# A change to a kernel

A Trainium2 kernel in raw Bass. Each change is traced through the code before it is run; then its result is given, and at the end why.

## The inputs

From the reference program:

~~~python
kernel_name = 'mk_adj_preln_d1_adj_r2_0ad647'
_drawn_inputs = setup_inputs
def setup_inputs(seed: int=0):
    np.random.seed(seed)
    _w = jnp.asarray
    def _rec_inputs():
        import jax
        import jax.numpy as jnp
        _gk = jax.random.key(seed)
        x = 7.22e-05 + 1 * jax.random.normal(jax.random.fold_in(_gk, 1), (64, 128, 1024), jnp.float32)
        _a = jax.random.bernoulli(jax.random.fold_in(_gk, 2), 0.0625, (128, 128))
        _a = jnp.logical_or(_a, jnp.swapaxes(_a, -1, -2))
        _a = jnp.logical_or(_a, jnp.eye(128, dtype=bool))
        _af = _a.astype(jnp.float32)
        _af = _af * jax.random.uniform(jax.random.fold_in(_gk, 3), (128, 128), jnp.float32, 0.05, 0.27663)
        adj = _af
        return (x, adj)
    x, adj = _rec_inputs()
    def _L0_gnn_setup():
        import jax, jax.numpy as jnp
        import numpy as np
        N, B, T = (1024, 16, 128)
        key = jax.random.key(seed)
        k1, k2, k3, k4 = jax.random.split(key, 4)
        x = jax.random.normal(k1, (B, T, N), dtype=jnp.float32)
        weight = jax.random.normal(k2, (T, T), dtype=jnp.float32) * (1.0 / np.sqrt(T))
        bias = jax.random.normal(k3, (T,), dtype=jnp.float32) * 0.01
        u = jax.random.uniform(k4, (N * N, 2), dtype=jnp.float32, minval=1e-06, maxval=1.0 - 1e-06)
        gumbel = -jnp.log(-jnp.log(u))
        return {'x': x, 'weight': weight, 'bias': bias, 'gumbel': gumbel}
    _L0_gnn_all = _L0_gnn_setup()
    _L0_gnn_in = {k: v for k, v in _L0_gnn_all.items() if k in ('bias', 'gumbel')}
    del _L0_gnn_all
    return {'x': x, 'adj': adj, 'L0_gnn_bias': _L0_gnn_in['bias'], 'L0_gnn_gumbel': _L0_gnn_in['gumbel']}
def setup_inputs(seed=0):
    import zlib
    import numpy as np
    out = dict(_drawn_inputs(seed))
    spreads = {}
    factors = {'L0_gnn_bias': 8.0, 'L0_gnn_gumbel': 12.466}
    for name, (base, spread) in spreads.items():
        noise = np.random.default_rng([zlib.crc32(name.encode()), seed]).standard_normal(out[name].shape)
        drawn = base * np.exp(spread * noise) if base else spread * noise
        out[name] = jnp.asarray(drawn.astype(out[name].dtype))
    for name, factor in factors.items():
        out[name] = (out[name] * factor).astype(out[name].dtype)
    return out
~~~

## The kernel

This version passes the check below. Parts that the changes do not touch are left out, as marked.

~~~python
from contextlib import ExitStack
import concourse.bass as bass
from concourse import mybir
FP32 = mybir.dt.float32
BF16 = mybir.dt.bfloat16
FP16 = mybir.dt.float16
# ... lines 7 to 13 stand in the diff
    HALF = 512
    QUARTER = 256
    PAIRS = B // 2
    EPS = 1e-5
    GROUP = 4
    ROUNDS = PAIRS // GROUP
    KEPT = 2 * ROUNDS
    XPAIRS = 8
    FOURS = XPAIRS // 2
    HPAIRS = 4
    LATE = 2
    QUADS = PAIRS // 2
    SPILLED = [0, 2] + list(range(GROUP, PAIRS - GROUP, GROUP))
    AHEAD = [1, 3]
    LATE_PAIRS = [PAIRS - 2, PAIRS - 1]
    ORDER = (LATE_PAIRS + AHEAD + SPILLED
# ... lines 30 to 37 left out
    HSLOTS = 3
    XSLOTS = 3
    RING = 3
    gum = gumbel.rearrange("(c p d) k -> c p (d k)", c=C, p=128)
    bias_col = bias.rearrange("(p a) -> p a", a=1)
    ctx = ExitStack()
    with ctx:
        def sb(name, shape, dt=FP32):
            return ctx.enter_context(nc.sbuf_tensor(name, shape, dt))
        def sem(name):
            return ctx.enter_context(nc.semaphore(name))
        ident = sb("ident", [128, 128])
        identb = sb("identb", [128, 128], BF16)
        identh = sb("identh", [128, 128], FP16)
        ones = sb("ones", [128, 128])
        w_sb = sb("w_sb", [128, T])
        bias_sb = sb("bias_sb", [128, 1])
# ... lines 55 to 60 left out
        node = sb("node", [128, 10, C])
        dmax = sb("dmax", [128, 4])
        main = sb("main", [128, 27136])
        bmem = sb("bmem", [128, 49 * HALF])
        def view(tile, at, size):
# ... lines 66 to 71 stand in the diff
        kept = view(bmem, 0, KEPT * N).rearrange("p (k n) -> p k n", k=KEPT)
        above = view(bmem, 0, C * N).rearrange("p (c n) -> p c n", c=C)
        graph = above
        adj = view(main, 4 * N, 4 * N).bitcast(BF16).rearrange("p (c n) -> p c n", c=C)
        nmask = view(main, 8 * N, 4 * N).bitcast(BF16).rearrange("p (c n) -> p c n", c=C)
        GSLOTS = 4
        gin = view(bmem, 16 * N + HALF, GSLOTS * 2 * N).rearrange("p (s n k) -> p s n k", s=GSLOTS, k=2)
        right = view(main, 12 * N, 2 * N).bitcast(FP16)
        KC = C // 2
        FROM = [max(i + 1, KC) for i in range(C)]
# ... lines 82 to 87 left out
        ring = view(main, 19 * N, RING * N).rearrange("p (s k n) -> p s k n", s=RING, k=4)
        u_keep = view(main, 22 * N, 7 * QUARTER)
        v_keep = view(main, 22 * N + 7 * QUARTER, 7 * QUARTER)
        first_two = view(main, 22 * N + 14 * QUARTER, HALF)
        both = view(main, 22 * N + 16 * QUARTER, QUARTER)
        spill = nc.dram_tensor("spill", [KEPT // 2, 128, 2 * N], FP32)
        ps = ctx.enter_context(nc.psum_tensor("ps", [128, 8, HALF], FP32))
        def bank(k, n=1):
            return ps[:, k:k + n, :].rearrange("p k n -> p (k n)")
# ... lines 97 to 114 left out
        def quarters(tile):
            return {(i, j): tile[:, i, QUARTER * j:QUARTER * (j + 1)] for i in range(2) for j in range(2)}
        def a_block(quad, i, j):
            return factor[:, quad % 2, 2 * i:2 * i + 2, HALF * j:HALF * (j + 1)]
# ... lines 119 to 124 stand in the diff
        def piece(slot, b):
            if b == 3:
                return ps[:, ZBANK, QUARTER * ON_Y[slot]:QUARTER * ON_Y[slot] + QUARTER]
            return ps[:, (YBANK if ON_Y[slot] else XBANK) + b, :]
        def done(quad, slot, b):
            return 28 * quad + 4 * slot + b + 1
        def result(quad, i, j):
            at = (2 * quad + i) % XSLOTS
            return xres[:, at, :, HALF * j:HALF * (j + 1)]
        def twice(piece_):
            return piece_.unsqueeze(1).to_broadcast([128, 2, QUARTER])
        small = bank(7)[:, 0:24].rearrange("p (k c b) -> p k c b", k=2, c=3)
        s_const = sem("s_const")
        s_in = sem("s_in")
        s_x = [sem(f"s_x{k}") for k in range(XPAIRS)]
        SINGLE = 3
        s_x_first = [sem(f"s_x_first{k}") for k in range(SINGLE)]
# ... lines 142 to 157 left out
        s_dve = sem("s_dve")
# ... lines 159 to 171 left out
        s_tr = sem("s_tr")
        s_sym = sem("s_sym")
        s_nm = sem("s_nm")
# ... lines 175 to 180 stand in the diff
        s_csq = sem("s_csq")
        s_lsq = sem("s_lsq")
        s_mask = sem("s_mask")
# ... lines 184 to 187 left out
        s_bits = sem("s_bits")
        s_scaled = sem("s_scaled")
        s_inner = sem("s_inner")
        s_spill = [sem(f"s_spill{k}") for k in range(KEPT // 2)]
        s_back = sem("s_back")
        s_res = [sem(f"s_res{k}") for k in range(XSLOTS)]
# ... lines 194 to 199 left out
        s_prod = sem("s_prod")
        s_zero = sem("s_zero")
        s_ycopy = sem("s_ycopy")
        s_ukeep = sem("s_ukeep")
        s_vkeep = sem("s_vkeep")
        s_first2 = sem("s_first2")
        s_fin = sem("s_fin")
        s_g22 = sem("s_g22")
# ... lines 208 to 213 stand in the diff
            if not isinstance(value, int) or value > 0:
                eng.wait_ge(s, value)
        def rounds_to_last(eng, count, body):
# ... lines 217 to 224 left out
        def blk(j):
            return slice(128 * j, 128 * j + 128)
        def half(j):
            return slice(HALF * j, HALF * j + HALF)
        def squares(i, c0, c1):
            return bank((0, 2, 6, 4, 0, 2, 4, 0)[i], 2)[:, c0:c1]
        def first_col(i):
            return 0 if i < KC else 128 * i
        def turned(i):
            return ps[:, 6 + i % 2, :].bitcast(FP16)
        PSUM3 = (6, 2, 4)
        def chunks(quad):
            if quad + 1 not in WEIGHED:
                return ()
# ... lines 239 to 246 stand in the diff
                             ).then_inc(s_spill[g], 16)
            for p in range(PAIRS):
                if p >= XPAIRS:
                    sp.wait_ge(s_h, 2 * (p - XPAIRS) + 2)
# ... lines 251 to 256 stand in the diff
            def load_gumbel(i):
                sp.dma_start(gin[:, i % GSLOTS, :, :].rearrange("p n k -> p (n k)"), gum[i, :, :]
                             ).then_inc(s_g[i % GSLOTS], 16)
# ... lines 260 to 264 left out
            for i in range(GSLOTS, C):
                sp.wait_ge(s_above, i - GSLOTS + 1)
# ... lines 267 to 269 left out
            def load_h(j):
                if j >= HSLOTS:
                    sp.wait_ge(s_chunk, 2 * (j - HSLOTS) + 2)
                sp.dma_start(hbuf[:, j % HSLOTS, :], x[STREAM[j], :, :]).then_inc(s_hload[j % HSLOTS], 16)
            def load_res(i):
                if i >= XSLOTS:
                    sp.wait_ge(s_st[i % XSLOTS], 16 * (i // XSLOTS))
# ... lines 277 to 282 stand in the diff
                    sp.wait_ge(s_low, 16 * quad + 16)
                else:
                    sp.wait_ge(s_pool, 8 * quad + 8)
                sp.dma_start(out[2 * ORDER[i]:2 * ORDER[i] + 2, :, :].rearrange("b t n -> t b n"),
                             xres[:, i % XSLOTS, :, :]).then_inc(s_st[i % XSLOTS], 16)
            sp.wait_ge(s_sum, 2)
# ... lines 289 to 297 stand in the diff
                        g = 2 * (quad + 1 - LOADED[0]) + k
                        sp.wait_ge(s_spill[g], 16)
                        sp.dma_start(factor[:, (quad + 1) % 2, 2 * k:2 * k + 2, :].rearrange("p b n -> p (b n)"),
                                     spill[g, :, :]).then_inc(s_back, 16)
                if quad:
                    store(2 * quad - 2)
# ... lines 304 to 306 left out
                if quad:
                    store(2 * quad - 1)
                    load_res(2 * quad + 1)
                for m in range(3):
                    j = 4 * turn + 3 + m
                    if quad + 1 in WEIGHED and j < len(STREAM):
                        load_h(j)
# ... lines 314 to 322 stand in the diff
            pool.memset(eps_sb[:, :], EPS / 4).then_inc(s_const, 1)
            pool.memset(hsum[:, :], 0.0).then_inc(s_const, 1)
            pool.wait_ge(s_const, 3)
            pool.affine_select(out=ident[:, :], in_=ones[:, :], compare_op=ALU.is_equal, fill=0.0, base=0,
                               pattern=[[-1, 128]], channel_multiplier=1).then_inc(s_const, 1)
            pool.wait_ge(s_const, 4)
            pool.tensor_copy(identb[:, :], ident[:, :]).then_inc(s_const, 1)
            pool.tensor_copy(identh[:, :], ident[:, :]).then_inc(s_const, 1)
            def add_even(r):
                for k in range(XPAIRS):
                    pair = r * XPAIRS + k
                    pool.wait_ge(s_h, pair * 2 + 1)
                    wait(pool, s_even, pair)
                    pool.tensor_tensor(hsum[:, :], hsum[:, :], h1[:, k % HPAIRS, 0, :], ALU.add).then_inc(s_even, 1)
            rounds(pool, PAIRS // XPAIRS, add_even)
# ... lines 338 to 343 left out
            for i in range(1, C - 3):
                pool.wait_ge(s_edge, i + 1)
                if i > 1:
# ... lines 347 to 354 stand in the diff
            def finish_here(quad, j):
                y = result(quad, 0, j)
                n = 8 * quad + 4 * j
# ... lines 358 to 360 left out
                pool.tensor_tensor(both, first_two[:, 0:QUARTER], first_two[:, QUARTER:HALF], ALU.add
                                   ).then_inc(s_pool, 1)
                pool.wait_ge(s_fin, 8 * quad + 4 * j + 4)
                add(y[:, 0, 0:QUARTER], first_two[:, 0:QUARTER], n)
# ... lines 365 to 370 stand in the diff
        @block.scalar
        def _(act):
            act.wait_ge(s_const, 2)
            act.activation(dmax[:, 3:4], eps_sb[:, :], ACT.Sqrt)
            def std(g, turn, b0=0, b1=4):
# ... lines 376 to 386 stand in the diff
            def first(r):
                start = isinstance(r, int) and r == 0
                end = isinstance(r, int) and r > 0
                for g in range(FOURS):
                    four = r * FOURS + g
                    if g or not start:
                        relu((2 * g - 2) % XPAIRS, r * XPAIRS + 2 * g - 2, four - 1)
                    if end and g == FOURS - 1:
                        std(g, four, 0, 2)
                    else:
                        std(g, four)
                    if g or not start:
                        relu((2 * g - 1) % XPAIRS, r * XPAIRS + 2 * g - 1, four - 1)
# ... lines 400 to 405 left out
            def keep(g, b):
                n = g * 2 + b
                act.wait_ge(s_hw, n + 1)
# ... lines 409 to 416 stand in the diff
                act.activation(wide[:, half(f)], hsum[:, half(f)], ACT.Square, scale=1.0 / B).then_inc(s_sq, 1)
            def keep_late(n, first_bank):
                act.wait_ge(s_late_hw, n + 1)
                act.activation(factor[:, 0, n, :], bank(first_bank, 2), ACT.Copy).then_inc(s_late, 1)
            keep_late(0, 2)
            act.wait_ge(s_guard, 1)
            act.activation(node[:, 1, :], node[:, 0, :], ACT.Sqrt).then_inc(s_root, 1)
            keep_late(1, 4)
            keep_late(2, 0)
            def relu_of(j):
                at, n = j % HSLOTS, STREAM[j]
# ... lines 428 to 435 stand in the diff
                if i:
                    act.wait_ge(s_cnt, i)
                act.activation(hsum[:, :], nmask[:, i, :], ACT.Copy, accum_out=node[:, 6, i:i + 1]
# ... lines 439 to 441 left out
            def square_right(i):
                if i < C - 1:
                    act.wait_ge(s_right, i + 1)
                act.activation(squares(i, first_col(i), N), squares(i, first_col(i), N), ACT.Square).then_inc(s_csq, 1)
            def square_left(i, j0, j1):
                act.wait_ge(s_left, i - KC + 1)
                act.activation(squares(i, 128 * j0, 128 * j1), turned(i)[:, 128 * j0:128 * j1], ACT.Square
                               ).then_inc(s_lsq, 1)
            for i in range(C):
                act.wait_ge(s_com, i + 1)
                if i < C - 1:
                    act.activation(right[:, RIGHT[i]:RIGHT[i + 1]], squares(i, 128 * FROM[i], N), ACT.Copy
                                   ).then_inc(s_right, 1)
                if i == C - 1:
                    square_left(i, 0, KC)
                    square_left(i, KC, i)
# ... lines 458 to 463 stand in the diff
                if bias:
                    act.activation(to[:, 0:QUARTER], from_[:, 0:QUARTER], ACT.Identity, bias=bias_sb[:, :])
                    act.activation(to[:, QUARTER:HALF], from_[:, QUARTER:HALF], ACT.Copy).then_inc(s, 1)
                else:
                    act.activation(to, from_, ACT.Copy).then_inc(s, 1)
# ... lines 469 to 479 left out
            for f in range(2):
                act.wait_ge(s_rep, 3 + f)
                act.activation(columns[:, half(f)], ps[:, 1 + f, :], ACT.Copy).then_inc(s_repc, 1)
            weigh(0, AFTER)
            def copy_y(quad, b):
                act.wait_ge(s_prod, done(quad, 0, b))
# ... lines 486 to 492 left out
            def keep_first_two(quad, slot, before):
                act.wait_ge(s_prod, done(quad, slot, 0))
                if before > 0:
                    act.wait_ge(s_pool, before)
                source = piece(slot, 0)
                act.activation(first_two[:, 0:QUARTER], source[:, 0:QUARTER], ACT.Identity, bias=bias_sb[:, :]
                               ).then_inc(s_first2, 1)
                act.activation(first_two[:, QUARTER:HALF], source[:, QUARTER:HALF], ACT.Copy).then_inc(s_first2, 1)
            def keep_bank(quad, slot, b, to, before, s):
                act.wait_ge(s_prod, done(quad, slot, b))
                if b == 0 and before > 0:
                    act.wait_ge(s_low, before)
                width = QUARTER if b == 3 else HALF
                move(to[:, HALF * b:HALF * b + width], piece(slot, b), b == 0, s)
            for quad in range(QUADS):
# ... lines 508 to 513 left out
                for b in range(4):
                    keep_bank(quad, 2, b, u_keep, 16 * quad, s_ukeep)
                    weigh(quad, (2, b))
                for b in range(4):
                    keep_bank(quad, 3, b, v_keep, 16 * quad - 8, s_vkeep)
                    weigh(quad, (3, b))
                weigh(quad, (4, 1))
                weigh(quad, (5, 1))
                keep_first_two(quad, 5, 8 * quad + 4)
                weigh(quad, (6, 1))
# ... lines 524 to 530 stand in the diff
            def aggregate(g, b0=0, b1=4):
                for b in range(b0, b1):
                    last = dve.bn_aggr(mv[:, g % 2, b, :], stats[:, g % 2, b, :])
                last.then_inc(s_mv, 1)
            def invert(g, turn, b0=0, b1=4):
                half, _, _, inv, *_ = rows(g, b0, b1)
                dve.wait_ge(s_std, turn + 1)
                dve.reciprocal(inv, half).then_inc(s_inv, 1)
            def quotient(g, turn, b0=0, b1=4):
                _, quot, _, inv, _, var = rows(g, b0, b1)
# ... lines 541 to 552 left out
            def set_rstd(g, turn, b0=0, b1=4):
                dve.wait_ge(s_newton, turn + 1)
                _, _, std_, again, *_ = rows(g, b0, b1)
                dve.reciprocal(rstd[:, batches(turn, b0, b1)], std_).then_inc(s_rstd, 1)
                dve.reciprocal(again, std_).then_inc(s_rstd, 1)
            def set_shift(g, turn, b0=0, b1=4):
                _, _, _, again, mean, _ = rows(g, b0, b1)
                dve.wait_ge(s_rstd, turn * 2 + 2)
                dve.scalar_tensor_tensor(out=shift[:, batches(turn, b0, b1)], in0=mean, scalar=-1.0, in1=again,
                                         op0=ALU.mult, op1=ALU.mult).then_inc(s_row, 1)
            def whole_chain(g, turn, b0=0, b1=4):
                invert(g, turn, b0, b1)
                quotient(g, turn, b0, b1)
                newton(g, turn, b0, b1)
                set_rstd(g, turn, b0, b1)
                set_shift(g, turn, b0, b1)
            def first(r):
                start = isinstance(r, int) and r == 0
                end = isinstance(r, int) and r > 0
# ... lines 572 to 578 stand in the diff
                            dve.wait_ge(s_x[k] if b else s_x_first[k], 16)
                        elif f == b == 0:
                            dve.wait_ge(s_x[k], (r + 1) * 16)
                        return dve.bn_stats(stats[:, g % 2, c // 2, 6 * f:6 * f + 6], xin[:, k, b, half(f)])
                    if at_once:
                        dve.wait_ge(s_bn, four)
                        aggregate(g - 1)
                        long_step(0)
                        whole_chain(g - 1, four - 1)
                        for c in range(1, 7):
                            if end and g == FOURS - 1 and c == 4:
                                dve.wait_ge(s_bn, four + 1)
# ... lines 591 to 597 left out
                    else:
                        long_step(0)
                        if before:
                            dve.wait_ge(s_bn, four)
# ... lines 602 to 626 left out
            def step(ins):
                chain[0] += 1
                ins.then_inc(s_dve, 1)
                dve.wait_ge(s_dve, chain[0])
# ... lines 631 to 648 left out
            dve.wait_ge(s_even, PAIRS)
            for f in range(2):
                dve.wait_ge(s_last_half if f == 0 else s_odd, PAIRS if f else 1)
                dve.tensor_tensor(hsum[:, half(f)], ps[:, f, :], hsum[:, half(f)], ALU.add).then_inc(s_sum, 1)
# ... lines 653 to 655 left out
            dve.tensor_scalar(node[:, 0, :], ps[:, 6, 0:C], 1e-24, None, ALU.max).then_inc(s_guard, 1)
            inverse_root(1, 1.0 / B)
            diagonal()
            for f in range(2):
                dve.wait_ge(s_rep, f + 1)
                dve.tensor_tensor(hsum[:, half(f)], ps[:, 6 + f, :], hsum[:, half(f)], ALU.mult).then_inc(s_unit, 1)
# ... lines 662 to 669 left out
            def outer_sums(quad):
                a11, a21, a22 = (a_block(quad, i, j) for i, j in ((0, 0), (1, 0), (1, 1)))
                ready(quad, True, 0)
                dve.tensor_tensor(sum1, a21, a22, ALU.add).then_inc(s_outer, 1)
                dve.tensor_tensor(a21, a11, a21, ALU.subtract).then_inc(s_outer, 1)
                dve.wait_ge(s_outer, 4 * quad + 1)
                dve.tensor_tensor(sum2, sum1, a11, ALU.subtract).then_inc(s_outer, 1)
            def outer_last(quad):
                dve.wait_ge(s_prod, done(quad, 2, 3))
                dve.tensor_tensor(sum2, a_block(quad, 0, 1), sum2, ALU.subtract).then_inc(s_outer, 1)
# ... lines 680 to 688 stand in the diff
                    elif slot in (2, 4):
                        dve.wait_ge(s_outer, 4 * quad + 3)
                    elif slot == 5:
                        dve.wait_ge(s_outer, 4 * quad + 4)
                    dve.tensor_tensor(s1, q[1, 0], q[1, 1], ALU.add).then_inc(s_comb, 1)
                elif k == 1:
                    dve.tensor_tensor(s3, q[0, 0], q[1, 0], ALU.subtract).then_inc(s_comb, 1)
                elif k == 2:
                    dve.wait_ge(s_comb, 4 * n + 1)
                    dve.tensor_tensor(s2, s1, q[0, 0], ALU.subtract).then_inc(s_comb, 1)
                else:
                    dve.wait_ge(s_comb, 4 * n + 3)
                    dve.tensor_tensor(s4, q[0, 1], s2, ALU.subtract).then_inc(s_comb, 1)
            def inner_sums(quad, slot):
                for k in range(4):
                    inner_sum(quad, slot, k)
            for i in range(C):
                if i < GSLOTS:
                    dve.wait_ge(s_above, i + 1)
                else:
# ... lines 709 to 715 stand in the diff
                dve.tensor_tensor(nmask[:, i, :], ps[:, 4 + i % 2, :].bitcast(BF16), adj[:, i, :], ALU.max
# ... lines 717 to 725 stand in the diff
                    if i >= KC:
                        dve.wait_ge(s_lsq, i - KC + 1 + f)
                    if i < C - 1 or f:
                        dve.wait_ge(s_csq, i + 1)
                        diag = squares(i, 128 * i, 128 * i + 128)
                        own = adj[:, i, blk(i)]
                        dve.scalar_tensor_tensor(out=own, in0=diag, scalar=1.0, in1=own, op0=ALU.is_gt,
                                                 op1=ALU.mult).then_inc(s_mask, 1)
# ... lines 734 to 744 stand in the diff
            step(dve.tensor_tensor(node[:, 5, :], node[:, 5, :], node[:, 8, :], ALU.mult))
            dve.tensor_scalar(node[:, 9, :], node[:, 5, :], dmax[:, 2:3], None, ALU.mult).then_inc(s_rows, 1)
            diagonal()
            dve.wait_ge(s_bits, 1)
            dve.memset(piece(0, 3), 0.0).then_inc(s_zero, 1)
            dve.wait_ge(s_rows, 1)
            made = [0]
            def scaled(i, f):
                dve.scalar_tensor_tensor(out=graph[:, i, half(f)], in0=graph[:, i, half(f)],
                                         scalar=node[:, 9, i:i + 1], in1=columns[:, half(f)],
                                         op0=ALU.mult, op1=ALU.mult).then_inc(s_scaled, 1)
                made[0] += 1
            def minus(to, a, b, after):
                dve.wait_ge(s_scaled, after)
                dve.tensor_tensor(to, a, b, ALU.subtract).then_inc(s_scaled, 1)
                made[0] += 1
                return made[0]
            def inner_of(q):
# ... lines 763 to 765 left out
                one = minus(t1, b[0, 1], b[0, 0], made[0] if t1 is b[0, 1] else start)
                two = minus(t2, b[1, 1], t1, one)
                dve.wait_ge(s_scaled, two)
                dve.tensor_tensor(t4, b[1, 0], t2, ALU.subtract).then_inc(s_inner, 1)
# ... lines 770 to 804 left out
            def finish(quad, j):
# ... lines 806 to 808 left out
                dve.wait_ge(s_res[2 * quad % XSLOTS], 16 * (2 * quad // XSLOTS + 1))
                dve.wait_ge(s_prod, done(quad, slot, 3))
                dve.tensor_tensor(y[:, 1, 0:QUARTER], piece(slot, 3), y[:, 1, 0:QUARTER], ALU.add
                                  ).then_inc(s_fin, 1)
                if not j:
                    dve.wait_ge(s_fin, n + 1)
                    dve.memset(piece(slot, 3), 0.0).then_inc(s_zero, 1)
                dve.tensor_tensor(y[:, 0, :], piece(slot, 2), y[:, 0, :], ALU.add).then_inc(s_fin, 1)
                dve.wait_ge(s_fin, n + 2)
                five, seven = (piece(slot, 1)[:, QUARTER * c:QUARTER * (c + 1)] for c in range(2))
                dve.tensor_tensor(y[:, :, QUARTER:HALF], twice(five), y[:, :, QUARTER:HALF], ALU.add
                                  ).then_inc(s_fin, 1)
                dve.wait_ge(s_fin, n + 3)
                low = y[:, 1, :].rearrange("p (k n) -> p k n", k=2)
                dve.tensor_tensor(low, twice(seven), low, ALU.add).then_inc(s_fin, 1)
            def add_kept(quad, slot, to, copied, s):
                for b in range(4):
                    at = to[:, HALF * b:HALF * b + (QUARTER if b == 3 else HALF)]
# ... lines 827 to 836 stand in the diff
                dve.wait_ge(made, 4 * quad + 4)
                dve.wait_ge(s_res[(2 * quad + 1) % XSLOTS], 16 * ((2 * quad + 1) // XSLOTS + 1))
                add(ch[1], ch[0])
                add(y[:, 0, :], kept_[:, 4 * QUARTER:6 * QUARTER])
                dve.wait_ge(s_low, n + 1)
                add(ch[3], ch[1])
                add(y[:, 1, 0:QUARTER], ch[6])
                dve.wait_ge(s_low, n + 2)
                add(y[:, :, QUARTER:HALF], twice(ch[2]))
                add(y[:, 0, 0:QUARTER], ch[0])
# ... lines 847 to 882 stand in the diff
            pe.wait_ge(s_in, 32)
            def times_weight(h, first_bank):
                for c in range(C):
                    last = pe.matmul(ps[:, first_bank + c // 4, blk(c % 4)], h[:, blk(c)], w_sb[:, :],
                                     start=True, stop=True)
                return last
            def late_times_weight(n, first_bank):
                pair = PAIRS - LATE + n // 2
                times_weight(h1[:, pair % HPAIRS, n % 2, :], first_bank).then_inc(s_late_hw, 1)
            def first(r):
                start = isinstance(r, int) and r == 0
                end = isinstance(r, int) and r > 0
# ... lines 895 to 898 left out
                for k in range(XPAIRS):
                    pair = r * XPAIRS + k
                    pe.wait_ge(s_h, pair * 2 + 2)
                    for f in range(2):
                        last = pe.matmul(ps[:, f, :], ident[:, :], h1[:, k % HPAIRS, 1, half(f)],
                                         start=start and k == 0, stop=True, skip_group_check=True)
                        if end and k == XPAIRS - 1 and f == 0:
                            last.then_inc(s_last_half, 1)
                    last.then_inc(s_odd, 1)
# ... lines 908 to 921 left out
            def column_sums(b):
                for j in range(C):
                    if j % KC == 0:
                        pe.wait_ge(s_sq, j // KC + 1)
                    last = pe.matmul(ps[:, b, j:j + 1], wide[:, blk(j)], ones[:, 0:1], start=True, stop=True)
                last.then_inc(s_col, 1)
            def replicate(first_bank, before):
                for j in range(C):
                    pe.wait_ge(s_diag, before + j + 1)
                    last = pe.matmul(ps[:, first_bank + j // 4, blk(j % 4)], ones[:, :], wide[:, blk(j)],
                                     start=True, stop=True)
                    if j % 4 == 3:
                        last.then_inc(s_rep, 1)
# ... lines 935 to 938 left out
            for i in range(C):
# ... lines 940 to 943 left out
                for f in range(2):
                    if i == 0:
                        pe.wait_ge(s_unit, f + 1)
                    last = pe.matmul(ps[:, PSUM3[i % 3] + f, :], hsum[:, blk(i)], hsum[:, half(f)],
                                     start=True, stop=True)
                last.then_inc(s_dot, 1)
# ... lines 950 to 952 left out
            def transposes(i):
                if i >= 2:
                    pe.wait_ge(s_sym, i - 1)
                for j in range(C):
                    last = pe.transpose(ps[:, 4 + i % 2, :].bitcast(BF16)[:, blk(j)], adj[:, j, blk(i)], identb[:, :])
                last.then_inc(s_tr, 1)
            def common(i, k):
                for f in range(2):
                    cols = slice(max(first_col(i), HALF * f), HALF * (f + 1))
                    if cols.start < cols.stop:
                        last = pe.matmul(squares(i, cols.start, cols.stop), nmask[:, k, blk(i)], nmask[:, k, cols],
                                         start=k == 0, stop=k == C - 1)
                if k == C - 1:
                    last.then_inc(s_com, 1)
            def left(i):
                if i >= KC + 2:
                    pe.wait_ge(s_lsq, i - KC - 1)
# ... lines 970 to 972 left out
                for j in range(i):
                    at = RIGHT[j] + 128 * (i - FROM[j])
                    last = pe.transpose(turned(i)[:, blk(j)], right[:, at:at + 128], identh[:, :])
                last.then_inc(s_left, 1)
# ... lines 977 to 1003 left out
            for part, source in enumerate((graph[:, C - 3, :], graph[:, C - 2, :], wide[:, :], graph[:, C - 1, :])):
                if part < 2:
                    pe.wait_ge(s_edge, C - 2 + part)
                elif part == 2:
                    pe.wait_ge(s_colsum, C - 4)
# ... lines 1009 to 1016 stand in the diff
            last.then_inc(s_bits, 1)
            def weigh(quad, at):
                for k, place in enumerate(chunks(quad)):
                    if place == at:
                        n = 8 * TURN[quad + 1] + k
# ... lines 1022 to 1025 left out
                        for c in range(KC):
                            last = pe.matmul(ps[:, WBANK, blk(c)], hbuf[:, j % HSLOTS, blk(KC * (k % 2) + c)],
                                             w_sb[:, :], start=True, stop=True)
                        last.then_inc(s_chunk, 1)
# ... lines 1030 to 1033 left out
            def free(quad, slot, b):
                if b == 3:
                    if slot == 0:
                        pe.wait_ge(s_zero, 2 * quad + 1)
                    elif slot == 1:
                        pe.wait_ge(s_ycopy, 4 * quad + 4)
                    elif slot == 2:
                        pe.wait_ge(s_zero, 2 * quad + 2)
                    elif slot == 3:
                        pe.wait_ge(s_ukeep, 4 * quad + 4)
                    elif slot == 4:
                        pe.wait_ge(s_vkeep, 4 * quad + 4)
                    elif slot == 5:
                        pe.wait_ge(s_g22, 4 * quad + 4)
                    elif slot == 6:
                        pe.wait_ge(s_fin, 8 * quad + 5)
                elif slot == 0:
                    if quad:
                        pe.wait_ge(s_g21, 4 * quad - 4 + b + 1)
                elif slot in (1, 2):
                    pe.wait_ge(s_ycopy, 4 * quad + b + 1)
                elif slot == 3:
                    pe.wait_ge(s_ukeep, 4 * quad + b + 1)
# ... lines 1057 to 1062 left out
                    pe.wait_ge(s_vkeep, 4 * quad + b + 1)
                elif slot == 6:
                    pe.wait_ge(s_g22, 4 * quad + b + 1)
            for quad in range(QUADS):
# ... lines 1067 to 1073 stand in the diff
                    if quad == 0:
                        pe.wait_ge(s_inner, slot + 1)
                    for b, parts in enumerate((((q[0, 0], moving[0, 0]), (s2, t2)),
                                               ((s1, t1), (s3, t3)),
                                               ((q[0, 1], moving[1, 0]), (s4, moving[1, 1])),
                                               ((q[1, 1], t4),))):
                        free(quad, slot, b)
                        for e, (left_, right_) in enumerate(parts):
                            for c in range(2):
                                last = pe.matmul(piece(slot, b)[:, QUARTER * e:QUARTER * (e + 1)], left_[:, blk(c)],
                                                 right_[:, c, :], start=slot in FRESH and b < 3 and e == c == 0,
                                                 stop=c == 1, skip_group_check=True)
                        last.then_inc(s_prod, 1)
# ... lines 1087 to 1104 left out
~~~

## The check

Each version is built for the chip and then run in the instruction-level simulator with its race detector on. The run must end, and the outputs must be finite and agree with the reference within bounds. A version can fail by a data race, a semaphore race, a deadlock, NaN or inf, wrong values, a read of memory that it has not written, or a refusal by the build. The simulator fills memory that was never written with NaN and refuses most reads of bytes that still belong to an earlier tile.

## Change 1, to the kernel above

~~~diff
--- before.py
+++ after.py
@@ -7,7 +7,6 @@
 ALU = mybir.AluOpType
 ACT = mybir.ActivationFunctionType
 AX_X = mybir.AxisListType.X
-RMAX = bass.bass_isa.ReduceOp.max
 def gnn_kernel(nc, x, weight, bias, gumbel, out):
     B, T, N = x.shape
     C = N // 128
@@ -66,6 +65,8 @@
             return tile[:, at:at + size]
         xin = view(main, 0, XPAIRS * 2 * N).rearrange("p (s b n) -> p s b n", s=XPAIRS, b=2)
         h1 = view(main, 16 * N, HPAIRS * 2 * N).rearrange("p (s b n) -> p s b n", s=HPAIRS, b=2)
+        dmax_diag = view(main, 26 * N + QUARTER, 128)
+        early = view(main, 12 * N, 2 * N).rearrange("p (s k n) -> p s k n", s=2, k=4)
         hsum = view(main, 24 * N, N)
         wide = view(main, 25 * N, N)
         columns = hsum
@@ -119,6 +120,11 @@
         def stationary(quad, slot):
             return quarters((a_block(quad, 0, 0), a_block(quad, 0, 1), sum2, sum1, a_block(quad, 1, 0), sum2,
                              a_block(quad, 1, 1))[slot])
+        EARLY = (3, 4)
+        def sums_of(quad, slot):
+            n = 7 * quad + slot
+            home = early[:, EARLY.index(n)] if n in EARLY else ring[:, n % RING]
+            return tuple(home[:, k, :] for k in range(4))
         XBANK, YBANK, ZBANK, WBANK = 0, 3, 6, 7
         ON_Y = (False, False, True, True, False, True, False)
         FRESH = (0, 4)
@@ -175,6 +181,7 @@
         s_cnt = sem("s_cnt")
         s_pmax = sem("s_pmax")
         s_gmax = sem("s_gmax")
+        s_every = sem("s_every")
         s_com = sem("s_com")
         s_right = sem("s_right")
         s_left = sem("s_left")
@@ -208,6 +215,7 @@
         s_g21 = sem("s_g21")
         s_pool = sem("s_pool")
         s_low = sem("s_low")
+        s_end = sem("s_end")
         s_st = [sem(f"s_st{k}") for k in range(XSLOTS)]
         block = ctx.enter_context(nc.Block())
         def wait(eng, s, value):
@@ -239,8 +247,6 @@
             return CHUNKS if quad else FIRST_CHUNKS
         @block.sync
         def _(sp):
-            sp.dma_start(w_sb[:, :], weight).then_inc(s_in, 16)
-            sp.dma_start(bias_sb[:, :], bias_col).then_inc(s_in, 16)
             def spill_group(g):
                 sp.wait_ge(s_kept, 2 * g + 2)
                 sp.dma_start(spill[g, :, :], kept[:, 2 * g:2 * g + 2, :].rearrange("p k n -> p (k n)")
@@ -251,6 +257,9 @@
                 if p < SINGLE:
                     sp.dma_start(xin[:, p, 0, :], x[2 * p, :, :]).then_inc(s_x_first[p], 16)
                     sp.dma_start(xin[:, p, 1, :], x[2 * p + 1, :, :]).then_inc(s_x[p], 16)
+                    if p == SINGLE - 1:
+                        sp.dma_start(w_sb[:, :], weight).then_inc(s_in, 16)
+                        sp.dma_start(bias_sb[:, :], bias_col).then_inc(s_in, 16)
                 else:
                     sp.dma_start(xin[:, p % XPAIRS, :, :], x[2 * p:2 * p + 2, :, :].rearrange("b t n -> t b n")
                                  ).then_inc(s_x[p % XPAIRS], 16)
@@ -277,6 +286,17 @@
                 sp.dma_start(xres[:, i % XSLOTS, :, :],
                              x[2 * ORDER[i]:2 * ORDER[i] + 2, :, :].rearrange("b t n -> t b n")
                              ).then_inc(s_res[i % XSLOTS], 16)
+            def columns_of(tile, b0, b1, j):
+                return tile[b0:b1, :, half(j)].rearrange("b t n -> t b n")
+            def store_last():
+                i, quad = PAIRS - 1, QUADS - 1
+                to = out[2 * ORDER[i]:2 * ORDER[i] + 2, :, :]
+                sp.wait_ge(s_low, 16 * quad + 16)
+                sp.dma_start(columns_of(to, 0, 2, 1), result(quad, 1, 1)).then_inc(s_st[i % XSLOTS], 16)
+                sp.wait_ge(s_end, 6)
+                sp.dma_start(columns_of(to, 0, 1, 0), result(quad, 1, 0)[:, 0:1, :]).then_inc(s_st[i % XSLOTS], 16)
+                sp.wait_ge(s_end, 8)
+                sp.dma_start(columns_of(to, 1, 2, 0), result(quad, 1, 0)[:, 1:2, :]).then_inc(s_st[i % XSLOTS], 16)
             def store(i):
                 quad = i // 2
                 if i % 2:
@@ -289,9 +309,11 @@
             for j in range(HSLOTS):
                 load_h(j)
             sp.wait_ge(s_bits, 1)
-            for i in range(XSLOTS):
-                load_res(i)
+            load_res(0)
+            load_res(1)
             for quad in range(QUADS):
+                if quad == 1:
+                    load_res(2)
                 if quad + 1 in LOADED:
                     sp.wait_ge(s_prod, 28 * quad)
                     for k in range(2):
@@ -314,9 +336,9 @@
                     if m == 0 and quad and quad + 1 < QUADS:
                         load_res(2 * quad + 2)
             store(PAIRS - 2)
-            store(PAIRS - 1)
+            store_last()
             for k in range(XSLOTS):
-                sp.wait_ge(s_st[k], 16 * len(range(k, PAIRS, XSLOTS)))
+                sp.wait_ge(s_st[k], 16 * (len(range(k, PAIRS, XSLOTS)) + (2 if k == (PAIRS - 1) % XSLOTS else 0)))
         @block.gpsimd
         def _(pool):
             pool.memset(ones[:, :], 1.0).then_inc(s_const, 1)
@@ -347,8 +369,6 @@
                     pool.wait_ge(s_colsum, i - 1)
                 pool.tensor_tensor(wide[:, :], graph[:, 0, :] if i == 1 else wide[:, :], graph[:, i, :], ALU.add
                                    ).then_inc(s_colsum, 1)
-            pool.wait_ge(s_pmax, 1)
-            pool.partition_all_reduce(dmax[:, 1:2], dmax[:, 0:1], 128, RMAX).then_inc(s_gmax, 1)
             def add(out_, in_, count):
                 pool.tensor_tensor(out_, out_, in_, ALU.add).then_inc(s_pool, 1)
                 return count + 1
@@ -365,6 +385,7 @@
                 pool.wait_ge(s_pool, n + 1)
                 add(y[:, 0, QUARTER:HALF], both, n)
                 add(y[:, 1, :].rearrange("p (k n) -> p k n", k=2), twice(both), n)
+            pool.wait_ge(s_inner, 7)
             for quad in range(QUADS):
                 finish_here(quad, 0)
                 finish_here(quad, 1)
@@ -376,11 +397,11 @@
                 act.wait_ge(s_mv, turn + 1)
                 act.activation(half_std[:, g % 2, b0:b1], mv[:, g % 2, b0:b1, 1], ACT.Sqrt, bias=eps_sb[:, :],
                                scale=0.25).then_inc(s_std, 1)
-            def relu(k, pair, four):
+            def relu(k, pair, four, both_of=(0, 1)):
                 act.wait_ge(s_row, four + 1)
                 wait(act, s_even, pair - HPAIRS + 1)
                 wait(act, s_odd, pair - HPAIRS + 1)
-                for b in range(2):
+                for b in both_of:
                     n = pair * 2 + b
                     act.activation(h1[:, k % HPAIRS, b, :], xin[:, k % XPAIRS, b, :], ACT.Relu,
                                    bias=shift[:, bass.ds(n, 1)], scale=rstd[:, bass.ds(n, 1)]).then_inc(s_h, 1)
@@ -409,8 +430,9 @@
                 act.activation(kept[:, bass.ds(n, 1), :], bank(2 + 2 * b, 2).rearrange("p (a n) -> p a n", a=1),
                                ACT.Copy).then_inc(s_kept, 1)
             rounds_to_last(act, PAIRS // XPAIRS, first)
-            relu(XPAIRS - 2, PAIRS - 2, PAIRS // 2 - 1)
+            relu(XPAIRS - 2, PAIRS - 2, PAIRS // 2 - 1, (0,))
             std(FOURS - 1, PAIRS // 2, 2, 4)
+            relu(XPAIRS - 2, PAIRS - 2, PAIRS // 2 - 1, (1,))
             relu(XPAIRS - 1, PAIRS - 1, PAIRS // 2)
             for f in range(2):
                 act.wait_ge(s_sum, f + 1)
@@ -428,8 +450,6 @@
                 act.wait_ge(s_hload[at], 16 * (j // HSLOTS + 1))
                 act.activation(hbuf[:, at, :], hbuf[:, at, :], ACT.Relu, bias=shift[:, n:n + 1],
                                scale=rstd[:, n:n + 1]).then_inc(s_relu, 1)
-            relu_of(0)
-            relu_of(1)
             keep_late(3, 0)
             def count(i):
                 act.wait_ge(s_nm, i + 1)
@@ -458,6 +478,8 @@
                 elif i >= KC:
                     square_left(i, 0, i)
                 square_right(i)
+            relu_of(0)
+            relu_of(1)
             act.wait_ge(s_guard, 2)
             act.activation(node[:, 1, :], node[:, 0, :], ACT.Sqrt).then_inc(s_root, 1)
             def move(to, from_, bias, s):
@@ -524,7 +546,6 @@
         @block.vector
         def _(dve):
             dve.wait_ge(s_const, 5)
-            dve.wait_ge(s_in, 32)
             def rows(g, b0, b1):
                 return (half_std[:, g % 2, b0:b1], *(small[:, g % 2, c, b0:b1] for c in range(3)),
                         mv[:, g % 2, b0:b1, 0], mv[:, g % 2, b0:b1, 1])
@@ -572,7 +593,7 @@
                 for g in range(FOURS):
                     four = r * FOURS + g
                     before = g >= 1 or not start
-                    at_once = start and g == 1 or end and g >= 2
+                    at_once = start and g == 1 or end and g == FOURS - 1
                     def long_step(c):
                         k, b, f = 2 * g + c // 4, c // 2 % 2, c % 2
                         if f == 0 and start and k < SINGLE:
@@ -680,9 +701,9 @@
             def inner_sum(quad, slot, k):
                 n = 7 * quad + slot
                 q = stationary(quad, slot)
-                s1, s2, s3, s4 = (ring[:, n % RING, e, :] for e in range(4))
+                s1, s2, s3, s4 = sums_of(quad, slot)
                 if k == 0:
-                    if n >= RING:
+                    if n >= RING and n not in EARLY:
                         dve.wait_ge(s_prod, 4 * (n - RING) + 4)
                     if slot < 2:
                         ready(quad, False, slot)
@@ -709,7 +730,6 @@
                     dve.wait_ge(s_above2, i - GSLOTS + 1)
                 dve.wait_ge(s_dot, i + 1)
                 dve.tensor_tensor(adj[:, i, :], bank(PSUM3[i % 3], 2), above[:, i, :], ALU.is_gt).then_inc(s_adj, 1)
-                inner_sum(0, i // 4, i % 4)
             dve.wait_ge(s_late_hw, 2 * LATE)
             for i in range(C):
                 dve.wait_ge(s_tr, i + 1)
@@ -717,9 +737,12 @@
                                   ).then_inc(s_sym, 1)
                 dve.wait_ge(s_sym, i + 1)
                 dve.tensor_tensor(nmask[:, i, blk(i)], nmask[:, i, blk(i)], identb[:, :], ALU.max).then_inc(s_nm, 1)
+                inner_sum(0, i // 4, i % 4)
             outer_sums(0)
             dve.wait_ge(s_cnt, C)
             dve.reduce_max(dmax[:, 0:1], node[:, 6, :], AX_X).then_inc(s_pmax, 1)
+            dve.wait_ge(s_pmax, 1)
+            dve.tensor_scalar(dmax_diag[:, :], ident[:, :], dmax[:, 0:1], None, ALU.mult).then_inc(s_gmax, 1)
             for i in range(C):
                 for f in range(1 if i < C - 1 else 2):
                     cols = slice(0, N) if i < C - 1 else half(f)
@@ -734,11 +757,16 @@
                         dve.wait_ge(s_mask, i + 1)
                     dve.tensor_tensor(graph[:, i, cols], squares(i, cols.start, cols.stop), adj[:, i, cols], ALU.mult
                                       ).then_inc(s_edge, 1)
+            dve.wait_ge(s_every, 1)
+            step(dve.reduce_max(dmax[:, 1:2], ps[:, 6, 0:128], AX_X))
+            step(dve.reciprocal(dmax[:, 2:3], dmax[:, 1:2]))
             inner_sums(0, 2)
-            dve.wait_ge(s_gmax, 1)
-            step(dve.reciprocal(dmax[:, 2:3], dmax[:, 1:2]))
+            dve.wait_ge(s_left, KC)
+            inner_sums(0, 3)
+            inner_sums(0, 4)
             dve.wait_ge(s_col, 2)
-            step(dve.tensor_scalar(node[:, 7, :], ps[:, 2, 0:C], dmax[:, 2:3], None, ALU.mult))
+            degrees = bank(2, 2).rearrange("p (c n) -> p c n", c=C)
+            step(dve.tensor_scalar(node[:, 7, :], degrees[:, :, 0], dmax[:, 2:3], None, ALU.mult))
             dve.tensor_scalar(node[:, 0, :], node[:, 7, :], 1e-6, None, ALU.max).then_inc(s_guard, 1)
             step(dve.tensor_scalar(node[:, 8, :], node[:, 7, :], 0.0, None, ALU.is_gt))
             inverse_root(2, 1.0)
@@ -827,10 +855,9 @@
                     dve.wait_ge(copied, 4 * quad + b + 1)
                     dve.wait_ge(s_prod, done(quad, slot, b))
                     dve.tensor_tensor(at, piece(slot, b), at, ALU.add).then_inc(s, 1)
-            def finish_kept(quad, j, kept_, made):
+            def finish_kept(quad, j, kept_, made, n):
                 y = result(quad, 1, j)
                 low = y[:, 1, :].rearrange("p (k n) -> p k n", k=2)
-                n = 16 * quad + (0 if j else 8)
                 ch = [kept_[:, QUARTER * c:QUARTER * (c + 1)] for c in range(7)]
                 def add(out_, in_):
                     dve.tensor_tensor(out_, out_, in_, ALU.add).then_inc(s_low, 1)
@@ -847,36 +874,65 @@
                 dve.wait_ge(s_low, n + 5)
                 add(y[:, 0, QUARTER:HALF], ch[1])
                 add(low, twice(ch[3]))
+            def finish_last():
+                quad = QUADS - 1
+                y = result(quad, 1, 0)
+                one, six, five, seven = (piece(6, c // 2)[:, QUARTER * (c % 2):QUARTER * (c % 2 + 1)] for c in range(4))
+                low = y[:, 1, :].rearrange("p (k n) -> p k n", k=2)
+                def add(out_, in_):
+                    dve.tensor_tensor(out_, in_, out_, ALU.add).then_inc(s_end, 1)
+                dve.wait_ge(s_low, 16 * quad + 8)
+                dve.wait_ge(s_prod, done(quad, 6, 0))
+                add(y[:, 0, :].rearrange("p (k n) -> p k n", k=2), twice(one))
+                add(low, twice(one))
+                dve.wait_ge(s_end, 1)
+                add(y[:, 0, QUARTER:HALF], six)
+                dve.wait_ge(s_end, 2)
+                add(low, twice(six))
+                dve.wait_ge(s_prod, done(quad, 6, 1))
+                dve.wait_ge(s_end, 4)
+                add(y[:, :, QUARTER:HALF], twice(five))
+                dve.wait_ge(s_prod, done(quad, 6, 2))
+                dve.wait_ge(s_end, 5)
+                add(y[:, 0, :], piece(6, 2))
+                add(low, twice(seven))
+                dve.wait_ge(s_prod, done(quad, 6, 3))
+                dve.wait_ge(s_end, 7)
+                add(y[:, 1, 0:QUARTER], piece(6, 3))
             for quad in range(QUADS):
                 if quad:
                     outer_sums(quad)
                     inner_sums(quad, 2)
-                    finish_kept(quad - 1, 0, u_keep, s_g21)
+                    finish_kept(quad - 1, 0, u_keep, s_g21, 16 * quad - 8)
                 else:
                     prepare(3)
-                inner_sums(quad, 3)
+                if quad:
+                    inner_sums(quad, 3)
                 finish(quad, 0)
                 if quad == 0:
                     prepare(4)
-                inner_sums(quad, 4)
-                if quad == 0:
+                if quad:
+                    inner_sums(quad, 4)
+                else:
                     prepare(5)
                 outer_last(quad)
                 inner_sums(quad, 5)
                 if quad == 0:
                     prepare(6)
                 inner_sums(quad, 6)
+                if quad == QUADS - 1:
+                    finish_kept(quad, 0, u_keep, s_ukeep, 16 * quad)
                 add_kept(quad, 4, v_keep, s_vkeep, s_g22)
                 if quad + 1 < QUADS:
                     inner_sums(quad + 1, 0)
-                finish_kept(quad, 1, v_keep, s_g22)
+                finish_kept(quad, 1, v_keep, s_g22, 16 * quad + (0 if quad + 1 < QUADS else 8))
                 finish(quad, 1)
-                add_kept(quad, 6, u_keep, s_ukeep, s_g21)
-                dve.wait_ge(s_g21, 4 * quad + 4)
-                dve.memset(piece(6, 3), 0.0).then_inc(s_zero, 1)
                 if quad + 1 < QUADS:
+                    add_kept(quad, 6, u_keep, s_ukeep, s_g21)
+                    dve.wait_ge(s_g21, 4 * quad + 4)
+                    dve.memset(piece(6, 3), 0.0).then_inc(s_zero, 1)
                     inner_sums(quad + 1, 1)
-            finish_kept(QUADS - 1, 0, u_keep, s_g21)
+            finish_last()
         @block.tensor
         def _(pe):
             pe.wait_ge(s_const, 6)
@@ -1009,8 +1065,11 @@
                 for j in range(C):
                     if part == 3:
                         pe.wait_ge(s_edge, C + j // KC)
-                    last = pe.matmul(ps[:, 2, j:j + 1], source[:, blk(j)], ones[:, 0:1], start=part == j == 0,
-                                     stop=True, skip_group_check=True)
+                    last = pe.matmul(ps[:, 2 + j // KC, blk(j % KC)], source[:, blk(j)], ones[:, :],
+                                     start=part == j % KC == 0, stop=True, skip_group_check=True)
+                if part == 1:
+                    pe.wait_ge(s_gmax, 1)
+                    pe.matmul(ps[:, 6, 0:128], ones[:, :], dmax_diag[:, :], start=True, stop=True).then_inc(s_every, 1)
             last.then_inc(s_col, 1)
             for b in range(YBANK, WBANK):
                 last = pe.matmul(ps[:, b, :], identb[:, :], nmask[:, 0, half(0)], start=True, stop=True)
@@ -1067,7 +1126,7 @@
                 for slot in range(7):
                     n = 7 * quad + slot
                     q = stationary(quad, slot)
-                    s1, s2, s3, s4 = (ring[:, n % RING, k, :] for k in range(4))
+                    s1, s2, s3, s4 = sums_of(quad, slot)
                     moving = MOVING[slot]
                     t1, t2, t3, t4 = inner[slot]
                     pe.wait_ge(s_comb, 4 * n + 4)
~~~

### Trace

1. The hunks, in the diff's order.
 - `RMAX` is dropped.
 - `dmax_diag` is placed at main 26N+256, 128 wide. `early` is placed at main 12N..14N as 2 slots x 4 x 256.
 - `sums_of` sends n=3 and n=4 to `early` and the rest to `ring`.
 - New semaphores `s_every` and `s_end`.
 - SP: the weight and bias loads come after the third x pair. `load_res(2)` moves to quad 1. `store_last` makes three stores, and the closing counts grow by 2.
 - Pool: the all-reduce is gone, and a wait on `s_inner` 7 is added.
 - ACT: `relu` is split by batch, and `relu_of(0)` and `relu_of(1)` move later.
 - DVE: the `s_in` wait is removed, `at_once` is narrowed, `inner_sum(0, ...)` moves to the symmetrising loop, the maximum is taken through PE, slots 3 and 4 of quad 0 come early, `degrees` reads banks 2 and 3, and the tail is reordered with `finish_last`.
 - PE: column sums go to banks 2 and 3, and a ones-matmul writes bank 6.

2. Space and legality of `dmax_diag`. It ends at 26N+384 = 27008, below 27136. `both` ends at 26N+256, where it begins, and `first_two` ends at 26N. Its writer is a DVE `tensor_scalar` of `ident` by `dmax[:, 0:1]`, after `s_pmax` 1. PE waits on `s_gmax` 1 before reading it. Both matmul operands are fp32 in SBUF with output in PSUM, so this is legal.

3. The mathematics of the maximum. `ones.T @ diag(d)` puts d[n] in column n of every partition. `reduce_max` over `ps[:, 6, 0:128]` then gives the global maximum. VectorE may read PSUM, so the value is right if the bank is intact at the read.

4. Does `early` collide with `right`, also at 12N..14N? `right` is read by the transposes in `left(i)`, for i = 4..7, each raising `s_left` by one. DVE waits on `s_left` >= KC = 4 before `inner_sums(0, 3)`. The last transposes read every earlier row's part, and matmuls complete in program order. That wait closes the question for `right`.

5. Is `load_res(2)` late enough for `early`? The definition of `xres` is left out, as are `FIRST_CHUNKS` and part of the SP loop. Whether its slot 2 covers 12N..14N, and which `s_chunk` value orders it after slot 4 of quad 0, cannot be settled from the printed lines. It stays open and carries no weight.

6. Column sums by hand: C=8, KC=4. For part 0, `start=part == j % KC == 0` is true at j=0 (bank 2) and j=4 (bank 3), and nowhere else. The Trainium skill's PSUM page says the first-matmul flag clears the written-bits over a whole bank, so the later parts accumulate correctly in both banks. j=0..3 fill bank 2 and j=4..7 fill bank 3. `squares(5)` used banks 2 and 3, and part 0 waits on `s_edge` 6, so edges 0..5 have been read out. Bank 6 at part 1 waits on `s_edge` 7, after row 6's `turned` data was used. The starts of these writes are closed.

7. How long must the banks hold? The readers on DVE are, in order:
 `dve.wait_ge(s_every, 1)` then `reduce_max(dmax[:, 1:2], ps[:, 6, 0:128], ...)`
 `inner_sums(0, 2)`, the `s_left` wait, `inner_sums(0, 3)`, `inner_sums(0, 4)`
 `dve.wait_ge(s_col, 2)` then `tensor_scalar(node[:, 7, :], degrees[:, :, 0], ...)`
 `degrees` is `bank(2, 2)`, so c=4..7 come from bank 3, at columns 0, 128, 256 and 384.

8. What does PE do after the sums? The hunk prints, with nothing between:
 `last.then_inc(s_col, 1)`
 `for b in range(YBANK, WBANK):`
 `last = pe.matmul(ps[:, b, :], identb[:, :], nmask[:, 0, half(0)], start=True, stop=True)`
 YBANK = 3 and WBANK = 7, so b = 3, 4, 5, 6, each writing all 512 columns. The first of these overwrites bank 3, which now holds half of the degrees. Before the change the sums were `ps[:, 2, j:j+1]`, in bank 2 alone, and the loop began at 3.

9. Does any wait order that write after the DVE read? PE's last wait before it is `s_edge` C + 7//4 = 9. The edge count is 7 for i<7 plus 2 for i=7, also 9. These increments precede all the DVE reads in step 7. The DVE read of bank 3 needs `s_col` 2, raised by the matmul immediately before the overwrite. DVE has no increment after that read which PE waits for before b=3. `s_comb`, `s_inner` and `s_zero` are waited for only later, in the product loop. The two accesses are unordered.

10. The same test for bank 6. `reduce_max` reads it after `s_every` 1 and after all edges. PE's b=6 write waits for nothing later than `s_edge` 9. That pair is unordered as well. Banks 4 and 5 held `squares(6)`, finished at `s_edge` 7, so they are safe.

11. Timing on bank 3. DVE still has twelve inner sums queued before the degree read if it is to start, while PE has one matmul. The overwrite would normally land first, leaving `nmask` values in columns 0, 128, 256 and 384 of bank 3. Overlap in one bank is also what the Trainium skill calls a collision, and it asks for a semaphore by bank. Wrong values would follow, but the unordered access is there first.

12. The remaining places. In `finish_last`, `s_end` counts 8 adds. The stores at 6 and 8 match: batch 0 takes its last add as the sixth, and batch 1 its last as the eighth. For `s_low`, quad 15 uses n = 16·quad for u and 16·quad + 8 for v, ending at 16·quad + 16, in agreement with `store_last`. The three stores need 2 extra completions, and the closing wait adds 2. Removing `s_in` from DVE is harmless in the printed lines, since PE keeps `pe.wait_ge(s_in, 32)`.

13. Weighing. The `early` reuse is undecided on hidden lines. The bank 3 and bank 6 overwrites lie wholly in printed lines and have no ordering on any schedule. The forecast is a data race on PSUM between PE's dummy matmuls and DVE's reads, ahead of any comparison of values.

Verdict before the run: it fails with a data race (chance of passing: 4 in 100).

### Result

The version failed with a data race.

~~~text
PsumBankConflict: PSUM bank conflict (core 0): PE WRITE(ps) and the earlier DVE READ(ps) both use PSUM bank 6, partitions 0-31, and nothing orders them: the earlier instruction is DVE instruction #371 and engine PE is only synchronized with DVE instructions through #370.
Prior Instruction I-2692 : DVE TensorReduce wait:S[s_every]>=1 out=[dt.float32@dmax_set+1:[[4, 128], [1, 1]]] in=[dt.float32@ps_set+3072:[[4096, 128], [1, 128]]] op=AluOpType.max axis=AxisListType.X  update:S[s_dve]++1
Current Instruction I-5505 :  PE Matmult out=[dt.float32@ps_set+3072:[[4096, 128], [1, 512]]] in=[dt.bfloat16@main_set+16384:[[54272, 128], [1, 512]], dt.bfloat16@identb_set:[[128, 128], [1, 128]]] start_tensor_calc=True stop_tensor_calc=True tile_size=(128, 128) tile_position=(0, 0)  update:S[s_bits]++1
~~~

## Trying a fix

Step 10 found this pair: PE's bank 6 write carries `s_bits`, and the earlier read, DVE #371, is the `reduce_max` waiting on `s_every`; PE is synchronized only through #370. Step 9's bank 3 pair needs the same cure: `s_guard` 2 follows both reads.

~~~diff
--- before.py
+++ after.py
@@ -1072,4 +1072,5 @@
                     pe.matmul(ps[:, 6, 0:128], ones[:, :], dmax_diag[:, :], start=True, stop=True).then_inc(s_every, 1)
             last.then_inc(s_col, 1)
+            pe.wait_ge(s_guard, 2)
             for b in range(YBANK, WBANK):
                 last = pe.matmul(ps[:, b, :], identb[:, :], nmask[:, 0, half(0)], start=True, stop=True)
~~~

DVE raises `s_guard` to 2 only after both `step` waits, so the reads of banks 6 and 3 precede the four PE writes. `s_col` 2 is raised before the new wait, and quad 0's slots 2 to 4 wait for no product, so no cycle is visible. The remaining risk is that `load_res(2)` may overwrite `early`, which rests on left-out lines, or that another fault was hidden behind this one. Chance of passing: 83 in 100.

The patched version failed with a data race.

~~~text
RaceCondition: Single-core race (core 0)
READ(main) without proper synchronization with prior op WRITE(main) that updates s_res2 to 16, but this READ only waited on s_res2 >= 0. The prior op is SDMA packets on HWDGE queue of SP (qSPDynamicHW) engines 0,1,2,3,4,5,6,7,8,9,10,11,12,13,14,15 (#61 on engine 0).
Prior Instruction I-154 :  SP DMACopy out=[dt.float32@main_set+12288:[[27136, 128], [1024, 2], [1, 1024]]] in=[dt.float32@in_x_set+262144:[[1024, 128], [131072, 2], [1, 1024]]] queue=qSPDynamicHW mode=Copy oob_is_err=True cce_op=AluOpType.bypass single_packet=False ant_dge_precooked=True  update:S[s_res2]+=16
[cut]
~~~

### A second try, on top of the first

The first fault is gone, and one it hid shows. The prior write, I-154, updates `s_res2` and fills main from element 12288 = 12N, 2 x 1024 wide: `load_res(2)` fills 12N..14N, all of `early`, as step 5 feared. The message is cut before it names the reader. Only `early` is newly kept there, so the read is likely a PE matmul of quad 0's slot 3 or 4 taking its `sums_of` operands. The change moved the load to quad 1, but its printed lines put no wait on those products. SP must wait for the last of them: `done(0, 4, 3)` = 0 + 16 + 3 + 1 = 20. PE reaches slot 4 after `s_comb` 20, so DVE's own uses are covered too. Slots 0 and 1 of `xres` end at 12N.

~~~diff
--- before.py
+++ after.py
@@ -314,4 +314,5 @@
             for quad in range(QUADS):
                 if quad == 1:
+                    sp.wait_ge(s_prod, done(0, 4, 3))
                     load_res(2)
                 if quad + 1 in LOADED:
~~~

The load then follows every PE read of `early`, and through `s_comb` every DVE use. Further on in quad 1 SP already waits for `s_pool` 8 in `store(0)`, likely a later event than product count 20, so the new wait should close no cycle. The readers of `xres` slot 2 in DVE's `finish(1, ...)` keep their wait on `s_res`. What remains is a fault later in the run, such as in `finish_last`, that neither run reached. Chance of passing: 85 in 100.

The patched version passed the check.

The pass confirms the two waits together. The `s_prod` 20 wait cures the second race: it holds `load_res(2)` until slot 4 of quad 0 has its products, and gives up only that part of the load's lead. That the reader was a PE matmul of slot 3 or 4 remains an inference, since the message is cut. That `s_pool` 8 comes later is borne out by printed lines: DVE's `add_kept(0, 4, ...)` waits for product count 20 before `finish(0, 1)`, and Pool waits for `s_fin` 8 from that call before its last adds. `s_guard` 2 cures both bank pairs, but also holds the matmuls for banks 4 to 6 until the degree read. The patched version was not run on a chip.

## Why change 1 failed

The rule that decides the first case, in the message and on the Trainium skill's PSUM page, is that two engines using one bank and quadrant must be ordered. The old kernel took the maximum on Pool and kept its sums in bank 2, outside the loop of dummy matmuls, so neither read needed a wait there.

A chip could give wrong results: the skill page gives collisions as an error with wrong reads if the two bank 6 accesses overlap, and the bank 3 degrees would likely be overwritten before twelve queued inner sums finish.

The second fault has its own rule: a DMA that refills bytes which an engine still reads must be issued after a wait or an explicit drain that orders it, directly or through another engine, after the completion of those reads. Here its place in a later `quad` of the SP loop does not order it after those reads. Before the change every slot's sums lay in `ring`, from 19N on, so a residual load into 12N..14N met none of them.

The trace in hindsight. The forecast was right, and the cause matches. Steps 9 and 10 decided it: PE waits only for `s_edge` 9, and both DVE reads come later. The recount holds: 7 + 2 edges, loop banks 3, 4, 5 and 6, and twelve inner sums ahead of the degree read. The first message confirms the bank 6 pair of step 10. The bank 3 pair of steps 8 and 9 rests on printed code, since no run reported it. Step 5 left `early` and the residual slot open. The first try's run answered it: slot 2 does cover 12N..14N, and nothing ordered its load against a read there. The patched version supplies that order and passes.

To carry over. When a reduction is moved from another engine into a PSUM bank, or sums spread to a further bank, list every later PE write to those banks, dummy bit-setting matmuls included, and find the wait that follows each read. When operands are placed in bytes that a DMA refills later, find the wait that holds the DMA until their last read; a later place in the issuing loop is not one.
